# Edge features, relative-index rows and first-layer results moved in wider DMAs: pair and four-group tiles, with separate arrival semaphores for edges, indices and windows

A Trainium2 kernel in raw Bass, reviewed for correctness before it was run.

## The reference

~~~python
import numpy as np
import jax
import jax.numpy as jnp
def _softmax(x, axis=-1):
    return jax.nn.softmax(x, axis=axis)
def _gelu(x):
    return jax.nn.gelu(x, approximate=True)
def _silu(x):
    return jax.nn.silu(x)
def _sigmoid(x):
    return jax.nn.sigmoid(x)
def _layernorm(x, axis=-1, eps=1e-05):
    m = jnp.mean(x, axis=axis, keepdims=True)
    v = jnp.var(x, axis=axis, keepdims=True)
    return (x - m) / jnp.sqrt(v + eps)
def _scatter_add(tgt, idx, src, axis=0):
    return tgt.at[idx].add(src)
def _segment_sum(src, seg, n):
    return jax.ops.segment_sum(src, seg, n)
kernel_name = 'mk_gnn_resnorm_d1_gnn_r8_2c6a2f'
def setup_inputs(seed: int=0):
    np.random.seed(seed)
    _w = jnp.asarray
    def _rec_inputs():
        import jax
        import jax.numpy as jnp
        _gk = jax.random.key(seed)
        x = -0.000202 + 1 * jax.random.normal(jax.random.fold_in(_gk, 1), (6250, 128), jnp.float32)
        _s = jax.random.randint(jax.random.fold_in(_gk, 2), (50000,), 0, 6250, jnp.int32)
        _d = jax.random.randint(jax.random.fold_in(_gk, 3), (50000,), 0, 6250, jnp.int32)
        _loop = jnp.arange(6250, dtype=jnp.int32)
        src = jnp.concatenate([_s, _d, _loop])
        dst = jnp.concatenate([_d, _s, _loop])
        _o = jnp.argsort(dst, stable=True)
        src = src[_o]
        dst = dst[_o]
        edge_attr_128 = -8.16379e-05 + 0.999858 * jax.random.normal(jax.random.fold_in(_gk, 12), (106250, 128), jnp.float32)
        return (x, src, dst, edge_attr_128)
    x, src, dst, edge_attr_128 = _rec_inputs()
    def _L0_gnn_setup():
        import jax, jax.numpy as jnp
        import numpy as np
        N = 6250
        E = 100000
        D = 128
        def _egat_conv(x, e, src, dst, W_ni, W_nj, W_fij, W_node, attn):
            f = (x @ W_ni.T)[src] + (x @ W_nj.T)[dst] + e @ W_fij.T
            f = jax.nn.leaky_relu(f, negative_slope=0.2)
            score = f @ attn
            m = jax.ops.segment_max(score, dst, num_segments=N)
            a = jnp.exp(score - m[dst])
            denom = jax.ops.segment_sum(a, dst, num_segments=N)
            a = a / denom[dst]
            h = x @ W_node.T
            h_out = jax.ops.segment_sum(h[src] * a[:, None], dst, num_segments=N)
            return (h_out, f)
        if __name__ == '__main__':
            out = reference(**setup_inputs())
            print(out.shape, out.dtype)
        key = jax.random.key(seed)
        ks = jax.random.split(key, 14)
        stdv = 1.0 / np.sqrt(D)
        u = lambda k, shape: jax.random.uniform(k, shape, jnp.float32, -stdv, stdv)
        inp = {'node_feats': jax.random.normal(ks[0], (N, D), jnp.float32), 'edge_feats': jax.random.normal(ks[1], (E, D), jnp.float32), 'src': jax.random.randint(ks[2], (E,), 0, N), 'dst': jax.random.randint(ks[3], (E,), 0, N), 'W1_ni': u(ks[4], (D, D)), 'W1_nj': u(ks[5], (D, D)), 'W1_fij': u(ks[6], (D, D)), 'W1_node': u(ks[7], (D, D)), 'attn1': u(ks[8], (D,)), 'W2_ni': u(ks[9], (D, D)), 'W2_nj': u(ks[10], (D, D)), 'W2_fij': u(ks[11], (D, D)), 'W2_node': u(ks[12], (D, D)), 'attn2': u(ks[13], (D,))}
        return inp
    _L0_gnn_all = _L0_gnn_setup()
    _L0_gnn_in = {k: v for k, v in _L0_gnn_all.items() if k in ('W1_ni', 'W1_nj', 'W1_fij', 'W1_node', 'attn1', 'W2_ni', 'W2_nj', 'W2_fij', 'W2_node', 'attn2')}
    del _L0_gnn_all
    return {'x': x, 'src': src, 'dst': dst, 'edge_attr_128': edge_attr_128, 'L0_gnn_W1_ni': _L0_gnn_in['W1_ni'], 'L0_gnn_W1_nj': _L0_gnn_in['W1_nj'], 'L0_gnn_W1_fij': _L0_gnn_in['W1_fij'], 'L0_gnn_W1_node': _L0_gnn_in['W1_node'], 'L0_gnn_attn1': _L0_gnn_in['attn1'], 'L0_gnn_W2_ni': _L0_gnn_in['W2_ni'], 'L0_gnn_W2_nj': _L0_gnn_in['W2_nj'], 'L0_gnn_W2_fij': _L0_gnn_in['W2_fij'], 'L0_gnn_W2_node': _L0_gnn_in['W2_node'], 'L0_gnn_attn2': _L0_gnn_in['attn2']}
def reference(x, src, dst, edge_attr_128, L0_gnn_W1_ni, L0_gnn_W1_nj, L0_gnn_W1_fij, L0_gnn_W1_node, L0_gnn_attn1, L0_gnn_W2_ni, L0_gnn_W2_nj, L0_gnn_W2_fij, L0_gnn_W2_node, L0_gnn_attn2):
    import jax
    import jax.numpy as jnp
    def _L0_gnn_ref(node_feats, edge_feats, src, dst, W1_ni, W1_nj, W1_fij, W1_node, attn1, W2_ni, W2_nj, W2_fij, W2_node, attn2):
        import jax, jax.numpy as jnp
        import numpy as np
        N = 6250
        E = 100000
        D = 128
        def _egat_conv(x, e, src, dst, W_ni, W_nj, W_fij, W_node, attn):
            f = (x @ W_ni.T)[src] + (x @ W_nj.T)[dst] + e @ W_fij.T
            f = jax.nn.leaky_relu(f, negative_slope=0.2)
            score = f @ attn
            m = jax.ops.segment_max(score, dst, num_segments=N)
            a = jnp.exp(score - m[dst])
            denom = jax.ops.segment_sum(a, dst, num_segments=N)
            a = a / denom[dst]
            h = x @ W_node.T
            h_out = jax.ops.segment_sum(h[src] * a[:, None], dst, num_segments=N)
            return (h_out, f)
        if __name__ == '__main__':
            out = reference(**setup_inputs())
            print(out.shape, out.dtype)
        h0, h1 = _egat_conv(node_feats, edge_feats, src, dst, W1_ni, W1_nj, W1_fij, W1_node, attn1)
        h0 = jax.nn.relu(h0) + node_feats
        h1 = jax.nn.relu(h1) + edge_feats
        h0b, _ = _egat_conv(h0, h1, src, dst, W2_ni, W2_nj, W2_fij, W2_node, attn2)
        return h0b + node_feats
    x = _layernorm(x + _L0_gnn_ref(x, edge_attr_128, src, dst, L0_gnn_W1_ni, L0_gnn_W1_nj, L0_gnn_W1_fij, L0_gnn_W1_node, L0_gnn_attn1, L0_gnn_W2_ni, L0_gnn_W2_nj, L0_gnn_W2_fij, L0_gnn_W2_node, L0_gnn_attn2), axis=-1)
    return x
_drawn_inputs = setup_inputs
def setup_inputs(seed=0):
    import zlib
    import numpy as np
    out = dict(_drawn_inputs(seed))
    spreads = {}
    factors = {'edge_attr_128': 3.312,
     'L0_gnn_W1_ni': 7.857,
     'L0_gnn_W1_nj': 8.0,
     'L0_gnn_W1_fij': 8.0,
     'L0_gnn_W1_node': 6.513,
     'L0_gnn_attn1': 8.0,
     'L0_gnn_W2_ni': 3.373,
     'L0_gnn_W2_nj': 7.436,
     'L0_gnn_W2_fij': 3.044}
    for name, (base, spread) in spreads.items():
        noise = np.random.default_rng([zlib.crc32(name.encode()), seed]).standard_normal(out[name].shape)
        drawn = base * np.exp(spread * noise) if base else spread * noise
        out[name] = jnp.asarray(drawn.astype(out[name].dtype))
    for name, factor in factors.items():
        out[name] = (out[name] * factor).astype(out[name].dtype)
    return out
~~~

## The kernel before

This version passed the check below.

Parts that the change does not touch are left out, as marked.

~~~python
import concourse.bass as bass
from concourse import mybir
from contextlib import ExitStack
N, E, D = 6250, 106250, 128
P = 128
TG = 4
GC = 8
GS = 4
WIN = 42
TC = TG * GC
W = TG * P
CH = -(-E // (TC * P))
NT = CH * TC
NG = CH * GC
NS = -(-(N + P) // W)
NP = NS * W
XB = 3
BIG = 1e38
SLOPE = 0.2
EPS = 1e-5
LAG = GC + 5
NB = 121
LEAD = 56
TAIL = 256
FILL = {0: 1, 1: 2, 2: 5, 3: 3, 4: 2, 5: 1}
SORTED = "dst lies in [0, N], its padding at N"
EARLY = CH - 2
READY = EARLY * 2 * NB - LEAD
SPEC = 20
AT_END = 8
FAR = 10
LATER = (EARLY + 1) * 2 * NB - LEAD
SINGLE = [(u,) for u in range(FAR)]
PAIRS = [(u, u + 1) for u in range(FAR, SPEC, 2)]
NEAR = SINGLE + PAIRS
NEAR_AT = {j - 1: (j,) for j in range(2, len(NEAR))}
NEAR_AT[0] = (0, 1)
TILES = -(-E // P)
SHORT = NT - TILES
AIDED = (CH - XB) // XB
AID_AT = 2 * XB - 1
IN_RANGE = "src lies in [0, N)"
ROWS_AT = [5, 7, 5, 6, 7, 6, 6, 7]
# ... lines 44 to 46 left out
    return at, max(0, min(ROWS_AT[g], P - at))
class Layer:
    def __init__(self, sem, gathered, n, edges_in, proj, table, h1_out):
        self.n = n
        self.edges_in, self.proj = edges_in, proj
        self.table, self.h1_out = table, h1_out
        self.loaded = [sem(f"loaded{n}_{g}") for g in range(GS)]
        self.gathered = gathered
        self.uses_before = [(n - 1) * ((CH + XB - 1 - b) // XB) for b in range(XB)]
        self.dst_in = sem(f"dst_in{n}")
        self.xt_made = sem(f"xt_made{n}") if h1_out is not None else None
        self.xt_copied = sem(f"xt_copied{n}") if h1_out is not None else None
        self.gap_made = sem(f"gap_made{n}") if h1_out is not None else None
        self.onehot_made = sem(f"onehot_made{n}")
        self.z_made = sem(f"z_made{n}")
        self.z_scaled = sem(f"z_scaled{n}")
        self.f_made = sem(f"f_made{n}")
        self.score_made = sem(f"score_made{n}")
        self.score_copied = sem(f"score_copied{n}")
        self.h1_made = sem(f"h1_made{n}")
        self.h1_stored = [sem(f"h1_stored{n}_{g}") for g in range(GS)] if h1_out is not None else None
        self.soft_pe = sem(f"soft_pe{n}")
        self.soft_dve = sem(f"soft_dve{n}")
        self.soft_act = sem(f"soft_act{n}")
        self.a_made = sem(f"a_made{n}")
        self.num_made = sem(f"num_made{n}")
        self.num_added = sem(f"num_added{n}")
# ... lines 74 to 76 left out
        self.h_made = sem(f"h_made{n}")
        self.proj_made = sem(f"proj_made{n}") if h1_out is not None else None
        self.rows_made = sem(f"rows_made{n}")
        self.rows_copied = sem(f"rows_copied{n}") if h1_out is not None else None
        self.high = sem(f"high{n}") if h1_out is not None else None
        self.rest = sem(f"rest{n}") if h1_out is not None else None
        self.middle = sem(f"middle{n}") if h1_out is not None else None
        self.low = sem(f"low{n}") if h1_out is not None else None
        self.var_made = sem(f"var_made{n}") if h1_out is None else None
        self.std_made = sem(f"std_made{n}") if h1_out is None else None
        self.norm_made = sem(f"norm_made{n}") if h1_out is None else None
        self.out_made = sem(f"out_made{n}") if h1_out is None else None
        self.ni_copied = sem(f"ni_copied{n}") if h1_out is not None else None
        self.slab_stored = sem(f"slab_stored{n}")
        self.line_in = sem(f"line_in{n}") if h1_out is None else None
        self.rows_in = sem(f"rows_in{n}") if h1_out is None else None
        self.aided_in = sem(f"aided_in{n}") if h1_out is None else None
        self.proj_stored = sem(f"proj_stored{n}") if h1_out is not None else None
class Parts:
    def __init__(self, sem, name):
# ... lines 97 to 117 left out
def program(nc, eT, xT, xrows, idxC, idxR, idxE, dstT, dstC, dst8, ends, w_fij1, w_ni1, w_nj1, w_node1, attn1,
            w_fij2, w_ni2, w_nj2, w_node2, attn2, out):
    f32, bf16, i32 = mybir.dt.float32, mybir.dt.bfloat16, mybir.dt.int32
    ALU, ACT = mybir.AluOpType, mybir.ActivationFunctionType
    DVE_, SP_, ACT_ = mybir.EngineType.DVE, mybir.EngineType.SP, mybir.EngineType.Activation
    proj = [nc.dram_tensor(f"proj{n}", [NP, 3 * D], bf16, kind="Internal").ap() for n in (1, 2)]
    x_table = nc.dram_tensor("x_table", [NP, 2 * D], f32, kind="Internal").ap()
    h0_table = nc.dram_tensor("h0_table", [NP, 2 * D], f32, kind="Internal").ap()
    h1T = nc.dram_tensor("h1T", [NG, P, W], f32, kind="Internal").ap()
    relrow = nc.dram_tensor("relrow", [NG, W], bf16, kind="Internal").ap()
    relrow_g = nc.dram_tensor("relrow_g", [NG, W], bf16, kind="Internal").ap()
    ctx = ExitStack()
    with ctx:
        def sb(name, shape, dt=f32):
            return ctx.enter_context(nc.sbuf_tensor(name, shape, dt))
        def pb(name):
            return ctx.enter_context(nc.psum_tensor(name, [P, W], f32))
        def sem(name):
            return ctx.enter_context(nc.semaphore(name))
        ident = sb("ident", [P, P])
        iota_row = sb("iota_row", [P, P])
        iota_col = sb("iota_col", [P, 1])
        iota_win = sb("iota_win", [P, 1])
        less_win = sb("less_win", [P, 1])
        less_col = sb("less_col", [P, 1])
# ... lines 143 to 147 left out
        FIJ, NI, NJ, NODE = 0, 1, 2, 3
        dst_rows = sb("dst_rows", [TC, P], i32)
        rel_col = sb("rel_col", [P, NT], bf16)
        fits = sb("fits", [1, 4], i32)
        span = sb("span", [1, NG])
        widest = sb("widest", [1, 1])
        base_row = sb("base_row", [1, NT], i32)
        group_row = sb("group_row", [1, NG], i32)
        part_row = sb("part_row", [1, NG], i32)
        cont = sb("cont", [1, NT + 1], bf16)
        keepA = sb("keepA", [1, NT + 1], bf16)
        keepE = sb("keepE", [1, NT + 1], bf16)
        penC = sb("penC", [1, NT + 1], bf16)
        penA = sb("penA", [1, NT + 1], bf16)
        penE = sb("penE", [1, NT + 1], bf16)
        edge_in = [sb(f"edge_in{g}", [P, W]) for g in range(GS)]
        window = [sb(f"window{g}", [P, 3 * TG, P], bf16) for g in range(GS // 2)]
        stage = sb("stage", [P, 2 * P])
        line = sb("line", [1, P], i32)
        rel_bc = [sb(f"rel_bc{g}", [P, W], bf16) for g in range(GS)]
        xsrc = [sb(f"xsrc{b}", [P, TC, 2 * P]) for b in range(XB)]
        node_of = sb("node_of", [P, 4], i32)
        missing = sb("missing", [P, SPEC], i32)
        idx_slot = [sb(f"idx_slot{b}", [P, TC], i32) for b in range(XB)]
        onehot = [sb(f"onehot{s}", [P, W], bf16) for s in range(2)]
        zc = [sb(f"zc{s}", [P, W]) for s in range(2)]
        h1 = [sb(f"h1_{s}", [P, W]) for s in range(GS)]
        fT = [sb(f"fT{s}", [P, W]) for s in range(2)]
        amat = [sb(f"amat{s}", [P, TG, P]) for s in range(2)]
        numT = sb("numT", [P, NP])
        score_sb = sb("score_sb", [TC, P])
        keep = sb("keep", [TC, P + 1])
        pen = sb("pen", [TC, P + 1])
# ... lines 181 to 233 left out
        pair = [ctx.enter_context(nc.psum_tensor(f"pair{s}", [P, 2 * W], f32)) for s in range(2)]
# ... lines 235 to 238 left out
        END_F, END_B = bSM[0:1, 128:128 + TC], bSM[0:1, 160:160 + TC]
        CD = bSM[0:TC, 192:194]
        SEND_F, SEND_B = bSM[0:1, 224:224 + TC], bSM[0:1, 256:256 + TC]
        SCD = bSM[0:TC, 288:290]
        ACOL, TCOL, CCOL = bSM[:, 320:320 + TC], bSM[:, 352:352 + TC], bSM[:, 384:385]
# ... lines 244 to 284 left out
        def slabs(eng, body):
# ... lines 286 to 291 left out
            for m in range(4 + 4 * turns, NS):
                body(m, m % 2, m % 4, m // 4)
        def reached(m, first):
            return not isinstance(m, int) or m >= first
        def back(m, q, t, by):
# ... lines 297 to 325 left out
        def _(sp):
            sp.dma_start(idx_slot[0][:, :], idxC[0, :, :]).then_inc(idx_in[0], 16)
            sp.dma_start(dst8_t[:, :, :], dst8).then_inc(rel8_in, 16)
            sp.dma_start(base_all[:, :], ends[0:1, :].partition_broadcast(P)).then_inc(graph_in, 16)
            sp.dma_start(dst_col[:, :], dstT).then_inc(graph_in, 16)
            sp.dma_start(base_row[:, :], ends[0:1, :]).then_inc(graph_in, 16)
# ... lines 332 to 334 left out
            def slab_in(arrived, used):
                def body(m, s, q, t):
                    above(sp, used, m - 3)
                    sp.dma_start(slab[q], xT[:, bass.ds(m * W, W)]).then_inc(arrived[q], 16)
                return body
            def ni_out(m, q):
# ... lines 341 to 350 left out
            sp.wait_ge(rel8_made, 1)
            sp.dma_start(relrow.rearrange("(p a) w -> p (a w)", a=2),
                         rel8.rearrange("p a e -> p (a e)")).then_inc(rel_stored, 16)
            sp.dma_start(relrow_g.rearrange("(p a) w -> p (a w)", a=2),
                         rel8g.rearrange("p a e -> p (a e)")).then_inc(rel_stored, 16)
            def slab_load(L, k):
                at, nb = slab_at(k)
                if L.n == 2 and isinstance(k, int) and k == 0:
                    sp.wait_ge(L1.h_made, CH)
                above(sp, L.h_made, k)
                sp.sem_inc(sp_passed, 1)
                sp.dma_start(xslab[:, 0:2 * nb], xT[:, bass.ds(at, 2 * nb)]).then_inc(L.slab_in, 16)
            def load_edges(L, n, q, narrow):
                sp.dma_start(edge_in[q][:, :], L.edges_in[bass.ds(n, 1), :, :].rearrange(
                    "o p w -> (o p) w")).then_inc(L.loaded[q], 16)
                sp.dma_start(rel_bc[q][:, :], (relrow_g if narrow else relrow)[bass.ds(n, 1), :].partition_broadcast(P)
                             ).then_inc(L.loaded[q], 16)
            def load_layer(L, narrow):
                def first_nodes(row, at, count, most):
                    _, first = nc.values_load_multi_w_load_instructions(
                        row[0:1, bass.ds(at, count)], engines=(SP_,), min_val=0, max_val=most,
                        skip_runtime_bounds_check_because=SORTED)
                    return first
                def chunk(c, idx_to):
                    if narrow:
                        first = first_nodes(part_row, c * GC, GC, 3 * N)
                    for g in range(GC):
                        n, q = c * GC + g, g % GS
                        if narrow and g == 5 and not (isinstance(c, int) and c < 2):
                            slab_load(L, c - 2)
                        above(sp, L.z_made, n - (GS - 1))
                        if g == GS - 1 and idx_to is not None:
                            sp.dma_start(idx_slot[idx_to][:, :], idxC[bass.ds(c + 2, 1), :, :].rearrange(
                                "o p t -> (o p) t")).then_inc(idx_in[idx_to], 16)
                        if g == GC - 2:
                            if isinstance(c, int) and c == 0:
                                if L.n == 2:
                                    sp.wait_ge(L1.soft_dve, CH * 6)
                            else:
                                sp.wait_ge(L.soft_dve, (c - 1) * 6 + 1)
                            sp.dma_start(dst_rows[:, :], dstC[bass.ds(c, 1), :, :].rearrange("o t p -> (o t) p")
                                         ).then_inc(L.dst_in, 16)
                        if L.h1_out is not None:
                            above(sp, L.h1_made, n - (GS - 1))
                        if not (L.n == 2 and isinstance(c, int) and n < GS):
                            load_edges(L, n, q, narrow)
                        if narrow:
                            sp.dma_start(window[q % 2][:, q // 2, :], L.proj.rearrange("n (h d) -> (n h) d", h=3)[
                                bass.ds(first[g], P), :]).then_inc(L.loaded[q], 16)
                        else:
                            first = first_nodes(base_row, n * TG, TG, N)
                            above(sp, L.z_made, n - 1)
                            sp.sem_inc(sp_passed, 1)
                            for i in range(TG):
                                sp.dma_start(window[q % 2][:, 3 * i:3 * i + 3, :].rearrange("p h d -> p (h d)"),
                                             L.proj[bass.ds(first[i], P), :]).then_inc(L.loaded[q], 16)
                        if L.h1_out is not None and not (isinstance(c, int) and n < GS):
                            store_h1(L, n - GS, q)
                return chunk
            def store_h1(L, n, q):
                sp.wait_ge(L.h1_made, n + 1)
                sp.dma_start(L.h1_out[bass.ds(n, 1), :, :].rearrange("o p w -> (o p) w"), h1[q][:, :]
                             ).then_inc(L.h1_stored[q], 16)
            def layer(L, narrow):
                chunk = load_layer(L, narrow)
                for c in range(XB):
                    chunk(c, (c + 2) % XB if c > 0 else None)
                turns = 0 if narrow else (CH - 2 - XB) // XB
                if not narrow:
# ... lines 420 to 427 left out
                if narrow:
                    slab_load(L, CH - 2)
                if L.n == 1:
                    sp.wait_ge(L.z_made, NG)
                    for c in range(XB - 1):
                        sp.dma_start(idx_slot[c][:, :], idxC[c, :, :]).then_inc(idx_in[c], 16)
                    for n in range(NG - GS, NG):
                        store_h1(L, n, n % GS)
                    for q in range(GS):
                        sp.wait_ge(L.h1_stored[q], 16 * (NG // GS))
                    sp.wait_ge(L.num_made, EARLY * GC)
                    for part, at in zip(near_idx, (0, 2 * AT_END * P)):
                        count = min(2 * AT_END * P, SPEC * P - at)
                        sp.dma_start(part[:, 0:count], idxE[0:1, at:at + count].partition_broadcast(P)
                                     ).then_inc(near_idx_in, 16)
                    if narrow:
                        sp.wait_ge(L.slab_stored, 16 * EARLY)
                    for n in range(GS):
                        load_edges(L2, n, n, narrow)
                if narrow:
                    slab_load(L, CH - 1)
                else:
                    slab_load(L, 0)
                    with sp.Fori(1, CH - 2) as k:
                        slab_load(L, k)
# ... lines 453 to 464 left out
            sp.wait_ge(rel_stored, 32)
            either(L1)
            sp.wait_ge(pad_copied, 16)
            sp.wait_ge(L1.proj_stored, 16 * CH)
            either(L2)
            sp.wait_ge(L2.slab_stored, 16 * CH)
        @block.gpsimd
        def _(pool):
            nc.gpsimd.iota(iota_row[:, :], [[1, P]], base=0, channel_multiplier=0,
                           allow_small_or_imprecise_dtypes=True).then_inc(iota_made, 1)
            nc.gpsimd.iota(iota_col[:, :], [[0, 1]], base=0, channel_multiplier=1,
                           allow_small_or_imprecise_dtypes=True).then_inc(iota_made, 1)
            nc.gpsimd.memset(ones[:, :], 1.0).then_inc(iota_made, 1)
# ... lines 478 to 515 left out
            def gather_early():
                b = XB - 1
                pool.wait_ge(idx_in[b], (L2.uses_before[b] + 1) * 16)
                pool.wait_ge(L1.num_made, EARLY * GC)
                pool.wait_ge(L1.slab_stored, 16 * EARLY)
                for i in range(SPEC):
                    ready = READY if i < FAR else LATER
                    if i == FAR:
                        pool.wait_ge(L1.slab_stored, 16 * (EARLY + 1))
                    pool.indirect_dma_start(
                        xsrc[b][:, i, :], None, h0_table[0:ready, :],
                        bass.IndirectOffsetOnAxis(ap=idx_slot[b][:, i:i + 1], axis=0),
                        bounds_check=ready - 1, oob_is_err=False).then_inc(early_in, 16)
            layer(L1)
            gather_early()
            pool.wait_ge(L1.slab_stored, 16 * CH)
            layer(L2)
        @block.scalar
        def _(act):
# ... lines 535 to 546 left out
            for q in range(4):
                act.wait_ge(p_parts.stored[q], 16 * slot_uses[q])
            act.dma_start(proj[1][N:NP, :], proj[0][N:NP, :]).then_inc(pad_copied, 16)
            def slab_tile(k):
                return near_rows if isinstance(k, int) and k == CH - 2 else nrows
            def slab_copies(L, k):
# ... lines 553 to 556 left out
                if isinstance(k, int) and k == CH - 2:
                    act.wait_ge(L.h1_stored[0], 16 * (NG // GS))
                act.wait_ge(L.rows_made, k + 1)
                nc.scalar.copy(rows[0:nb, :, 0:P], bXT[0:nb, 0:2 * P].rearrange("p (b d) -> p b d", d=P)
# ... lines 561 to 600 left out
            def layer(L, narrow):
                def slot(c, g, front, soft, aid):
# ... lines 603 to 625 left out
                    if L.n == 1 and isinstance(c, int) and n < 2 * GC - 1:
                        copy_rows(n + 1, 1 - s)
                    if L.n == 2 and aid is not None:
                        aided_rows(*aid, c, g)
                def aided_rows(turn, u, begins, c, g):
                    if turn == 2 and g == GC - 3 and begins:
                        act.dma_start(line[:, :], idxR[bass.ds(u + 1, 1), :]).then_inc(L.line_in, 16)
                    if turn == 2 and g == GC - 2 and reached(u, 0):
                        act.wait_ge(L.rows_in, u * (16 * P) + 16 * P)
# ... lines 635 to 644 left out
                    _, rows = nc.values_load_multi_w_load_instructions(
                        line[0:1, at:at + count], engines=(ACT_,), min_val=0, max_val=N - 1,
                        skip_runtime_bounds_check_because=IN_RANGE)
                    for p, row in enumerate(rows):
                        act.dma_start(stage[at + p:at + p + 1, :], L.table[bass.ds(row, 1), :]).then_inc(L.rows_in, 16)
                def gap(c, g):
                    n, s, q = c * GC + g, g % 2, g % GS
                    act.wait_ge(L.loaded[q], (c * (GC // GS) + g // GS + 1) * (48 if narrow else 96))
                    above(act, L.z_made, n - 1)
                    nc.scalar.activation(onehot[s][:, :], rel_bc[q][:, :], ACT.Abs,
                                         bias=(less_win if narrow else less_col)[:, 0:1]).then_inc(L.gap_made, 1)
                def one_hot(c, g):
                    n, s = c * GC + g, g % 2
                    act.wait_ge(L.gap_made, n + 1)
                    nc.scalar.activation(onehot[s][:, :], onehot[s][:, :], ACT.Relu, bias=ones[:, 0:1], scale=-1.0
                                         ).then_inc(L.onehot_made, 1)
                def copy_rows(n, s):
# ... lines 662 to 680 left out
                if L.n == 2:
                    act.wait_ge(L1.slab_stored, 16 * CH)
                turn(1, True, True, (2, -1, True))
                turn(2, True, True, (0, 0, False))
# ... lines 685 to 712 left out
            def either(L):
                with act.If(fit == 1):
                    layer(L, True)
                with act.Else():
                    layer(L, False)
            either(L1)
            either(L2)
        @block.tensor
        def _(pe):
# ... lines 722 to 728 left out
                for b in range(TG):
                    last = mm(both[s][:, b, :, :], slab[q][:, b * P:b * P + P], wts[:, NI:NJ + 1, :],
                              start=True, stop=True)
                last.then_inc(p_made, 1)
            slabs(pe, project)
            def layer(L, narrow):
                ready = 48 if narrow else 96
                fij, ni = wts[:, (L.n - 1) * 4 + FIJ, :], wts[:, (L.n - 1) * 4 + NI, :]
                def transposed_rows(n):
                    b, g = n // GC, n % GC
                    pe.wait_ge(L.gathered[b][g], 16 * TG)
                    above(pe, L.xt_copied, n)
                    for i in range(TG):
                        last = tp(bXT[:, i * P:i * P + P], xsrc[b][:, g * TG + i, 0:P], ident[:, :])
                    last.then_inc(L.xt_made, 1)
                def z_sum(c, g, b, rounds):
                    x_only = L.n == 1 and isinstance(c, int) and c < 2
                    n, s, q = c * GC + g, g % 2, g % GS
                    above(pe, L.f_made if L.h1_out is None else L.h1_made, n - 1)
                    pe.wait_ge(L.loaded[q], (c * (GC // GS) + g // GS + 1) * ready)
                    mm(bZ[s][:, :], fij, edge_in[q][:, :], start=True, stop=False)
                    if x_only:
                        pe.wait_ge(L.xt_copied, n + 1)
                        mm(bZ[s][:, :], ni, xsT[s][:, :], start=False, stop=False)
                    else:
                        uses = rounds + (L.uses_before[b] + 1)
# ... lines 755 to 765 left out
                            pe.wait_ge(L.gathered[b][g], rounds * (16 * (TG - 1)) + earlier)
                        else:
                            pe.wait_ge(L.gathered[b][g], uses * (16 * TG) - 16 * short)
                        for i in range(TG):
                            mm(bZ[s][:, i * P:i * P + P], xsrc[b][:, g * TG + i, P:2 * P], ident[:, :],
                                      start=False, stop=False, is_transpose=True, skip_group_check=True)
                    pe.wait_ge(L.onehot_made, n + 1)
                    if narrow:
                        last = mm(bZ[s][:, :], window[q % 2][:, q // 2, :], onehot[s][:, :], start=False, stop=True)
                    else:
                        for i in range(TG):
                            for part in range(3):
                                mm(bZ[s][:, i * P:i * P + P], window[q % 2][:, 3 * i + part, :],
                                   onehot[s][:, i * P:i * P + P], start=False, stop=False, skip_group_check=True)
                        last = mm(bZ[s][:, :], zero_row[:, :], onehot[s][0:1, :], start=False, stop=True)
                    last.then_inc(L.z_made, 1)
                def scores(c, g):
# ... lines 783 to 819 left out
                def slab_sum(k, added):
# ... lines 821 to 824 left out
                    else:
                        above(pe, L.h_made, k)
                        if isinstance(k, int) and k == 0:
                            pe.wait_ge(L1.rows_copied, CH)
                    mm(bXT[:, 0:2 * nb], wts[:, (L.n - 1) * 4 + NODE, :], numT[:, bass.ds(at, 2 * nb)],
                       start=True, stop=True).then_inc(L.sum_made, 1)
                def slab_rest(k):
# ... lines 832 to 834 left out
                    if L.n == 2:
                        if isinstance(k, int) and k == 0:
                            pe.wait_ge(L1.low, CH)
                        above(pe, L.out_made, k)
                        for b in range(2):
# ... lines 840 to 850 left out
                def near_products(j):
                    pe.wait_ge(near_made, NEAR[j][-1] + 1)
                    if j == 0:
                        pe.wait_ge(L1.ni_copied, CH)
                        pe.wait_ge(L1.rows_copied, CH)
                        pe.wait_ge(L1.low, CH)
                    if j == 1:
                        pe.wait_ge(L1.h_made, CH)
                    if j >= 2:
                        pe.wait_ge(fixed, NEAR[j - 2][-1] + 1)
# ... lines 861 to 871 left out
                def turn(c, b, rounds, front, soft):
                    fill = FILL if isinstance(c, int) and c == CH else {}
                    for g in range(GC):
# ... lines 875 to 908 left out
                        if g in fill:
                            if g == 0:
                                pe.wait_ge(L.f_made if L.h1_out is None else L.h1_made, NG)
                            keep_busy(fill[g])
                if L.n == 1:
# ... lines 914 to 944 left out
        def _(dve):
# ... lines 946 to 980 left out
            thirds = amat[0][:, 0, 0:WIN]
            step(v.tensor_scalar(thirds, iota_row[:, 1:WIN + 1], 3.0, iota_col[:, 0:1], ALU.mult, ALU.is_le))
            step(v.tensor_reduce(iota_win[:, :], thirds, mybir.AxisListType.X, ALU.add))
            v.tensor_scalar(less_win[:, :], iota_win[:, :], -1.0, None, ALU.mult).then_inc(less_made, 1)
            v.tensor_scalar(less_col[:, :], iota_col[:, :], -1.0, None, ALU.mult).then_inc(less_made, 1)
            for h in range(4):
                at, nb = slab_at(CH - 2 + h // 2)
                v.tensor_scalar(node_of[:, h:h + 1], iota_col[:, :], float(at + h % 2 * nb), None, ALU.add
                                ).then_inc(node_made, 1)
            def project(m, s, q, t):
# ... lines 991 to 1000 left out
            v.tensor_copy(attn_at[:, :, TC - 1], attn[:, :]).then_inc(attn_made, 1)
            dve.wait_ge(fits_made, 1)
            fit = v.value_load(fits[0:1, 0:1], min_val=0, max_val=1)
            def layer(L, narrow):
                one = L.h1_out is not None
                step = Steps(dve, L.dve_step)
                ready = 48 if narrow else 96
                cols = lambda a: a[:, :].rearrange("p (n i) -> p n i", i=TG if narrow else 1)
                if L.n == 1:
                    v.tensor_tensor(cols(rel_col), cols(dst_col), cols(base_all)[:, :, 0:1].broadcast_to(
                        tuple(cols(dst_col).shape)), ALU.subtract)
                v.memset(rowC[:, :], -BIG)
                v.memset(sumC[:, :], 0.0)
# ... lines 1014 to 1029 left out
                def chain(k, at, ends_f, ends_b, from_before, row, back, pa, pe_, pc, op0, op1, last):
                    dve.wait_ge(L.soft_pe, k * 5 + at - 1)
                    v.tensor_tensor(u1[0:1, :], ends_f, pc[0:1, bass.ds(k * TC + 1, TC)], op0)
                    if from_before is None:
                        v.tensor_copy(row[0:1, 0:1], row[0:1, TC:TC + 1])
                    else:
# ... lines 1036 to 1092 left out
                def add_sums(n, s, node=None):
                    nodes = [node] if narrow else first_nodes(base_row, n * TG, TG)
                    dve.wait_ge(L.num_made, n + 1)
                    for i, node in enumerate(nodes):
                        w = WIN if narrow else P
                        win = numT[:, bass.ds(node, w)]
                        ins = v.tensor_tensor(win, win, bAG[s][:, i * P:i * P + w], ALU.add)
                        if i < len(nodes) - 1:
# ... lines 1101 to 1104 left out
                def first_nodes(row, at, count):
                    _, vals = nc.values_load_multi_w_load_instructions(
                        row[0:1, bass.ds(at, count)], engines=(DVE_,), min_val=0, max_val=N,
                        skip_runtime_bounds_check_because=SORTED)
                    return vals
                def one_hot(c, g):
                    n, s, q = c * GC + g, g % 2, g % GS
                    dve.wait_ge(L.loaded[q], (c * (GC // GS) + g // GS + 1) * ready)
                    above(dve, L.z_made, n - 1)
                    v.tensor_scalar(onehot[s][:, :], rel_bc[q][:, :], (iota_win if narrow else iota_col)[:, 0:1], None,
                                    ALU.is_equal).then_inc(L.onehot_made, 1)
                def slab_h(k):
                    at, nb = slab_at(k)
                    dve.wait_ge(L.slab_in, (k + 1) * 16)
                    dve.wait_ge(L.sum_made, k + 1)
                    above(dve, L.proj_made if one else L.rows_made, k)
# ... lines 1121 to 1156 left out
                def find_missing():
                    b = XB - 1
                    dve.wait_ge(idx_in[b], (L2.uses_before[b] + 1) * 16)
                    v.tensor_scalar(missing[:, 0:FAR], idx_slot[b][:, 0:FAR], float(READY), None, ALU.is_ge
                                    ).then_inc(missing_made, 1)
                    v.tensor_scalar(missing[:, FAR:SPEC], idx_slot[b][:, FAR:SPEC], float(LATER), None, ALU.is_ge
                                    ).then_inc(missing_made, 1)
                    dve.wait_ge(node_made, 4)
                    dve.wait_ge(near_idx_in, 32)
                    for q in range(1, GS):
                        dve.wait_ge(L1.h1_stored[q], 16 * (NG // GS))
                def make_near(j):
                    if j >= 2:
                        dve.wait_ge(fix_made, NEAR[j - 2][-1] + 1)
                    for u in NEAR[j]:
                        first = 0 if u < FAR else 2
                        shape = (P, 4 - first, P)
                        v.tensor_tensor(near[u], idx_of(u).unsqueeze(1).broadcast_to(shape),
                                        node_of[:, first:4].unsqueeze(2).broadcast_to(shape), ALU.is_equal
                                        ).then_inc(near_made, 1)
                def fill_missing(j):
# ... lines 1178 to 1184 left out
                def turn(c, front, soft):
                    static = isinstance(c, int)
                    due = lambda n: not static or 0 <= n < NG
                    begin = c * GC - LAG - 1
                    if static and not due(begin):
                        skip = min(GC, max(0, -begin))
                    else:
                        skip = 0
                    count = min(GC - skip, NG - begin - skip) if static else GC
                    nodes = [None] * GC
                    if narrow and count > 0:
# ... lines 1196 to 1198 left out
                    for g in range(GC):
                        n, s, q = c * GC + g, g % 2, g % GS
                        if not one and front and not (static and n == NG - 1):
                            one_hot(c, g + 1)
                        if not one and static and n > 0 and n in NEAR_AT:
# ... lines 1204 to 1219 left out
                            weighted_onehot(n - LAG + 1, (g - LAG + 1) % GC, True)
                        if front:
                            dve.wait_ge(L.z_scaled, n + 1)
                            above(dve, L.score_made, n - 1)
                            v.tensor_tensor(fT[s][:, :], bZ[s][:, :], zc[s][:, :], ALU.max).then_inc(L.f_made, 1)
                            if one:
                                above(dve, L.h1_stored[q], (c * (GC // GS) + g // GS) * 16)
                                v.scalar_tensor_tensor(h1[q][:, :], bZ[s][:, :], 0.0, edge_in[q][:, :],
                                                       ALU.max, ALU.add).then_inc(L.h1_made, 1)
                        if not one and static and n - 1 in NEAR_AT:
                            for j in NEAR_AT[n - 1]:
                                fill_missing(j)
                        if soft:
# ... lines 1233 to 1290 left out
            def either(L):
                with dve.If(fit == 1):
                    layer(L, True)
                with dve.Else():
                    layer(L, False)
            either(L1)
            either(L2)
STEPS = {1: 42, 2: 42}
def kernel(**inputs):
# ... lines 1300 to 1308 left out
    srcp = np.concatenate([src, np.zeros(ep - E, src.dtype)])
    dstp = np.concatenate([dst, np.full(ep - E, N, dst.dtype)])
    edgep = np.concatenate([edges, np.zeros((ep - E, D), edges.dtype)])
    xp = np.concatenate([x, np.zeros((NP - N, D), x.dtype)])
    t = np.ascontiguousarray
    arrays = {
        "eT": t(edgep.reshape(NG, W, D).transpose(0, 2, 1)),
        "xT": t(xp.T),
        "xrows": t(x),
        "idxC": t(srcp.reshape(CH, TC, P).transpose(0, 2, 1)),
        "idxR": t(srcp.reshape(CH, TC, P)[AID_AT:AID_AT + XB * AIDED:XB, TC - 1, :]),
        "idxE": t(srcp.reshape(CH, TC, P)[XB - 1, 0:SPEC].reshape(1, SPEC * P)),
        "dstT": t(dstp.reshape(NT, P).T),
        "dstC": t(dstp.reshape(CH, TC, P)),
        "dst8": t(dstp.reshape(NT // 8, 8, P)),
        "ends": t(dstp.reshape(NT, P)[:, [0, P - 1]].T),
    }
    for layer in ("1", "2"):
        for w in ("fij", "ni", "nj", "node"):
            arrays[f"w_{w}{layer}"] = t(np.asarray(inputs[f"L0_gnn_W{layer}_{w}"]).T)
        arrays[f"attn{layer}"] = t(np.asarray(inputs[f"L0_gnn_attn{layer}"]).reshape(D, 1))
    nc = bacc.Bacc("TRN2", target_bir_lowering=False, num_devices=1)
    args = {n: nc.dram_tensor(n, a.shape, _mybir.dt.from_np(a.dtype), kind="ExternalInput").ap()
            for n, a in arrays.items()}
    out = nc.dram_tensor("out", (N, D), _mybir.dt.from_np(x.dtype), kind="ExternalOutput").ap()
# ... lines 1334 to 1337 left out
~~~

## The change

The change cuts the number of DMAs that the SP queue issues per group. Edge features and the first layer's edge outputs now move two groups at a time through `edge_pair` and `h1_pair`, and the broadcast relative-index rows move four groups at a time through `rel_four`. The single `loaded` semaphore is split into `edge_pair_in`, `rel_in` and `window_in`, so each engine waits only for the data that it reads. The DRAM layouts `eT` and `h1T` are regrouped into pairs to keep each transfer contiguous per partition.

~~~diff
--- before.py
+++ after.py
@@ -49,9 +49,11 @@
     def __init__(self, sem, gathered, n, edges_in, proj, table, h1_out):
         self.n = n
         self.edges_in, self.proj = edges_in, proj
         self.table, self.h1_out = table, h1_out
-        self.loaded = [sem(f"loaded{n}_{g}") for g in range(GS)]
+        self.edge_pair_in = [sem(f"edge_pair_in{n}_{p}") for p in range(GS // 2)]
+        self.rel_in = [sem(f"rel_in{n}_{h}") for h in range(GC // GS)]
+        self.window_in = [sem(f"window_in{n}_{q}") for q in range(GS)]
         self.gathered = gathered
         self.uses_before = [(n - 1) * ((CH + XB - 1 - b) // XB) for b in range(XB)]
         self.dst_in = sem(f"dst_in{n}")
         self.xt_made = sem(f"xt_made{n}") if h1_out is not None else None
@@ -63,9 +65,9 @@
         self.f_made = sem(f"f_made{n}")
         self.score_made = sem(f"score_made{n}")
         self.score_copied = sem(f"score_copied{n}")
         self.h1_made = sem(f"h1_made{n}")
-        self.h1_stored = [sem(f"h1_stored{n}_{g}") for g in range(GS)] if h1_out is not None else None
+        self.h1_stored = [sem(f"h1_stored{n}_{p}") for p in range(GS // 2)] if h1_out is not None else None
         self.soft_pe = sem(f"soft_pe{n}")
         self.soft_dve = sem(f"soft_dve{n}")
         self.soft_act = sem(f"soft_act{n}")
         self.a_made = sem(f"a_made{n}")
@@ -122,9 +124,9 @@
     DVE_, SP_, ACT_ = mybir.EngineType.DVE, mybir.EngineType.SP, mybir.EngineType.Activation
     proj = [nc.dram_tensor(f"proj{n}", [NP, 3 * D], bf16, kind="Internal").ap() for n in (1, 2)]
     x_table = nc.dram_tensor("x_table", [NP, 2 * D], f32, kind="Internal").ap()
     h0_table = nc.dram_tensor("h0_table", [NP, 2 * D], f32, kind="Internal").ap()
-    h1T = nc.dram_tensor("h1T", [NG, P, W], f32, kind="Internal").ap()
+    h1T = nc.dram_tensor("h1T", [NG // 2, P, 2 * W], f32, kind="Internal").ap()
     relrow = nc.dram_tensor("relrow", [NG, W], bf16, kind="Internal").ap()
     relrow_g = nc.dram_tensor("relrow_g", [NG, W], bf16, kind="Internal").ap()
     ctx = ExitStack()
     with ctx:
@@ -159,20 +161,23 @@
         keepE = sb("keepE", [1, NT + 1], bf16)
         penC = sb("penC", [1, NT + 1], bf16)
         penA = sb("penA", [1, NT + 1], bf16)
         penE = sb("penE", [1, NT + 1], bf16)
-        edge_in = [sb(f"edge_in{g}", [P, W]) for g in range(GS)]
+        edge_pair = [sb(f"edge_pair{p}", [P, 2 * W]) for p in range(GS // 2)]
+        edge_in = [edge_pair[q // 2][:, q % 2 * W:(q % 2 + 1) * W] for q in range(GS)]
         window = [sb(f"window{g}", [P, 3 * TG, P], bf16) for g in range(GS // 2)]
         stage = sb("stage", [P, 2 * P])
         line = sb("line", [1, P], i32)
-        rel_bc = [sb(f"rel_bc{g}", [P, W], bf16) for g in range(GS)]
+        rel_four = [sb(f"rel_four{h}", [P, GS * W], bf16) for h in range(GC // GS)]
+        rel_bc = [rel_four[g // GS][:, g % GS * W:(g % GS + 1) * W] for g in range(GC)]
         xsrc = [sb(f"xsrc{b}", [P, TC, 2 * P]) for b in range(XB)]
         node_of = sb("node_of", [P, 4], i32)
         missing = sb("missing", [P, SPEC], i32)
         idx_slot = [sb(f"idx_slot{b}", [P, TC], i32) for b in range(XB)]
         onehot = [sb(f"onehot{s}", [P, W], bf16) for s in range(2)]
         zc = [sb(f"zc{s}", [P, W]) for s in range(2)]
-        h1 = [sb(f"h1_{s}", [P, W]) for s in range(GS)]
+        h1_pair = [sb(f"h1_pair{p}", [P, 2 * W]) for p in range(GS // 2)]
+        h1 = [h1_pair[q // 2][:, q % 2 * W:(q % 2 + 1) * W] for q in range(GS)]
         fT = [sb(f"fT{s}", [P, W]) for s in range(2)]
         amat = [sb(f"amat{s}", [P, TG, P]) for s in range(2)]
         numT = sb("numT", [P, NP])
         score_sb = sb("score_sb", [TC, P])
@@ -359,13 +364,15 @@
                     sp.wait_ge(L1.h_made, CH)
                 above(sp, L.h_made, k)
                 sp.sem_inc(sp_passed, 1)
                 sp.dma_start(xslab[:, 0:2 * nb], xT[:, bass.ds(at, 2 * nb)]).then_inc(L.slab_in, 16)
-            def load_edges(L, n, q, narrow):
-                sp.dma_start(edge_in[q][:, :], L.edges_in[bass.ds(n, 1), :, :].rearrange(
-                    "o p w -> (o p) w")).then_inc(L.loaded[q], 16)
-                sp.dma_start(rel_bc[q][:, :], (relrow_g if narrow else relrow)[bass.ds(n, 1), :].partition_broadcast(P)
-                             ).then_inc(L.loaded[q], 16)
+            def load_edges(L, m, p):
+                sp.dma_start(edge_pair[p][:, :], L.edges_in[bass.ds(m, 1), :, :].rearrange(
+                    "o p w -> (o p) w")).then_inc(L.edge_pair_in[p], 16)
+            def load_rel(L, m, h, narrow):
+                fours = (relrow_g if narrow else relrow).rearrange("(m a) w -> m (a w)", a=GS)
+                sp.dma_start(rel_four[h][:, :], fours[bass.ds(m, 1), :].partition_broadcast(P)
+                             ).then_inc(L.rel_in[h], 16)
             def load_layer(L, narrow):
                 def first_nodes(row, at, count, most):
                     _, first = nc.values_load_multi_w_load_instructions(
                         row[0:1, bass.ds(at, count)], engines=(SP_,), min_val=0, max_val=most,
@@ -389,29 +396,33 @@
                             else:
                                 sp.wait_ge(L.soft_dve, (c - 1) * 6 + 1)
                             sp.dma_start(dst_rows[:, :], dstC[bass.ds(c, 1), :, :].rearrange("o t p -> (o t) p")
                                          ).then_inc(L.dst_in, 16)
-                        if L.h1_out is not None:
-                            above(sp, L.h1_made, n - (GS - 1))
-                        if not (L.n == 2 and isinstance(c, int) and n < GS):
-                            load_edges(L, n, q, narrow)
+                        ahead_of = L.n == 2 and isinstance(c, int) and n < GS
+                        if g % GS == 0 and not ahead_of:
+                            load_rel(L, c * (GC // GS) + g // GS, g // GS, narrow)
+                        if g % 2 == 1:
+                            if L.h1_out is not None:
+                                above(sp, L.h1_made, n - (GS - 1))
+                            if not ahead_of:
+                                load_edges(L, c * (GC // 2) + g // 2, q // 2)
                         if narrow:
                             sp.dma_start(window[q % 2][:, q // 2, :], L.proj.rearrange("n (h d) -> (n h) d", h=3)[
-                                bass.ds(first[g], P), :]).then_inc(L.loaded[q], 16)
+                                bass.ds(first[g], P), :]).then_inc(L.window_in[q], 16)
                         else:
                             first = first_nodes(base_row, n * TG, TG, N)
                             above(sp, L.z_made, n - 1)
                             sp.sem_inc(sp_passed, 1)
                             for i in range(TG):
                                 sp.dma_start(window[q % 2][:, 3 * i:3 * i + 3, :].rearrange("p h d -> p (h d)"),
-                                             L.proj[bass.ds(first[i], P), :]).then_inc(L.loaded[q], 16)
-                        if L.h1_out is not None and not (isinstance(c, int) and n < GS):
-                            store_h1(L, n - GS, q)
+                                             L.proj[bass.ds(first[i], P), :]).then_inc(L.window_in[q], 16)
+                        if L.h1_out is not None and g % 2 == 1 and not (isinstance(c, int) and n < GS):
+                            store_h1(L, n - GS, q // 2, c * (GC // 2) + g // 2 - GS // 2)
                 return chunk
-            def store_h1(L, n, q):
+            def store_h1(L, n, p, m):
                 sp.wait_ge(L.h1_made, n + 1)
-                sp.dma_start(L.h1_out[bass.ds(n, 1), :, :].rearrange("o p w -> (o p) w"), h1[q][:, :]
-                             ).then_inc(L.h1_stored[q], 16)
+                sp.dma_start(L.h1_out[bass.ds(m, 1), :, :].rearrange("o p w -> (o p) w"), h1_pair[p][:, :]
+                             ).then_inc(L.h1_stored[p], 16)
             def layer(L, narrow):
                 chunk = load_layer(L, narrow)
                 for c in range(XB):
                     chunk(c, (c + 2) % XB if c > 0 else None)
@@ -430,21 +441,22 @@
                 if L.n == 1:
                     sp.wait_ge(L.z_made, NG)
                     for c in range(XB - 1):
                         sp.dma_start(idx_slot[c][:, :], idxC[c, :, :]).then_inc(idx_in[c], 16)
-                    for n in range(NG - GS, NG):
-                        store_h1(L, n, n % GS)
-                    for q in range(GS):
-                        sp.wait_ge(L.h1_stored[q], 16 * (NG // GS))
+                    for n in range(NG - GS + 1, NG, 2):
+                        store_h1(L, n, n % GS // 2, n // 2)
+                    for p in range(GS // 2):
+                        sp.wait_ge(L.h1_stored[p], 16 * (NG // GS))
                     sp.wait_ge(L.num_made, EARLY * GC)
                     for part, at in zip(near_idx, (0, 2 * AT_END * P)):
                         count = min(2 * AT_END * P, SPEC * P - at)
                         sp.dma_start(part[:, 0:count], idxE[0:1, at:at + count].partition_broadcast(P)
                                      ).then_inc(near_idx_in, 16)
                     if narrow:
                         sp.wait_ge(L.slab_stored, 16 * EARLY)
-                    for n in range(GS):
-                        load_edges(L2, n, n, narrow)
+                    load_rel(L2, 0, 0, narrow)
+                    for p in range(GS // 2):
+                        load_edges(L2, p, p)
                 if narrow:
                     slab_load(L, CH - 1)
                 else:
                     slab_load(L, 0)
@@ -647,12 +659,13 @@
                         skip_runtime_bounds_check_because=IN_RANGE)
                     for p, row in enumerate(rows):
                         act.dma_start(stage[at + p:at + p + 1, :], L.table[bass.ds(row, 1), :]).then_inc(L.rows_in, 16)
                 def gap(c, g):
+                    c, g = (c + 1, 0) if g == GC else (c, g)
                     n, s, q = c * GC + g, g % 2, g % GS
-                    act.wait_ge(L.loaded[q], (c * (GC // GS) + g // GS + 1) * (48 if narrow else 96))
+                    act.wait_ge(L.rel_in[g // GS], (c + 1) * 16)
                     above(act, L.z_made, n - 1)
-                    nc.scalar.activation(onehot[s][:, :], rel_bc[q][:, :], ACT.Abs,
+                    nc.scalar.activation(onehot[s][:, :], rel_bc[g][:, :], ACT.Abs,
                                          bias=(less_win if narrow else less_col)[:, 0:1]).then_inc(L.gap_made, 1)
                 def one_hot(c, g):
                     n, s = c * GC + g, g % 2
                     act.wait_ge(L.gap_made, n + 1)
@@ -731,9 +744,9 @@
                               start=True, stop=True)
                 last.then_inc(p_made, 1)
             slabs(pe, project)
             def layer(L, narrow):
-                ready = 48 if narrow else 96
+                ready = 16 if narrow else 16 * TG
                 fij, ni = wts[:, (L.n - 1) * 4 + FIJ, :], wts[:, (L.n - 1) * 4 + NI, :]
                 def transposed_rows(n):
                     b, g = n // GC, n % GC
                     pe.wait_ge(L.gathered[b][g], 16 * TG)
@@ -744,9 +757,9 @@
                 def z_sum(c, g, b, rounds):
                     x_only = L.n == 1 and isinstance(c, int) and c < 2
                     n, s, q = c * GC + g, g % 2, g % GS
                     above(pe, L.f_made if L.h1_out is None else L.h1_made, n - 1)
-                    pe.wait_ge(L.loaded[q], (c * (GC // GS) + g // GS + 1) * ready)
+                    pe.wait_ge(L.edge_pair_in[q // 2], (c * (GC // GS) + g // GS + 1) * 16)
                     mm(bZ[s][:, :], fij, edge_in[q][:, :], start=True, stop=False)
                     if x_only:
                         pe.wait_ge(L.xt_copied, n + 1)
                         mm(bZ[s][:, :], ni, xsT[s][:, :], start=False, stop=False)
@@ -768,8 +781,9 @@
                             pe.wait_ge(L.gathered[b][g], uses * (16 * TG) - 16 * short)
                         for i in range(TG):
                             mm(bZ[s][:, i * P:i * P + P], xsrc[b][:, g * TG + i, P:2 * P], ident[:, :],
                                       start=False, stop=False, is_transpose=True, skip_group_check=True)
+                    pe.wait_ge(L.window_in[q], (c * (GC // GS) + g // GS + 1) * ready)
                     pe.wait_ge(L.onehot_made, n + 1)
                     if narrow:
                         last = mm(bZ[s][:, :], window[q % 2][:, q // 2, :], onehot[s][:, :], start=False, stop=True)
                     else:
@@ -1003,9 +1017,8 @@
             fit = v.value_load(fits[0:1, 0:1], min_val=0, max_val=1)
             def layer(L, narrow):
                 one = L.h1_out is not None
                 step = Steps(dve, L.dve_step)
-                ready = 48 if narrow else 96
                 cols = lambda a: a[:, :].rearrange("p (n i) -> p n i", i=TG if narrow else 1)
                 if L.n == 1:
                     v.tensor_tensor(cols(rel_col), cols(dst_col), cols(base_all)[:, :, 0:1].broadcast_to(
                         tuple(cols(dst_col).shape)), ALU.subtract)
@@ -1107,12 +1120,13 @@
                         row[0:1, bass.ds(at, count)], engines=(DVE_,), min_val=0, max_val=N,
                         skip_runtime_bounds_check_because=SORTED)
                     return vals
                 def one_hot(c, g):
+                    c, g = (c + 1, 0) if g == GC else (c, g)
                     n, s, q = c * GC + g, g % 2, g % GS
-                    dve.wait_ge(L.loaded[q], (c * (GC // GS) + g // GS + 1) * ready)
+                    dve.wait_ge(L.rel_in[g // GS], (c + 1) * 16)
                     above(dve, L.z_made, n - 1)
-                    v.tensor_scalar(onehot[s][:, :], rel_bc[q][:, :], (iota_win if narrow else iota_col)[:, 0:1], None,
+                    v.tensor_scalar(onehot[s][:, :], rel_bc[g][:, :], (iota_win if narrow else iota_col)[:, 0:1], None,
                                     ALU.is_equal).then_inc(L.onehot_made, 1)
                 def slab_h(k):
                     at, nb = slab_at(k)
                     dve.wait_ge(L.slab_in, (k + 1) * 16)
@@ -1162,10 +1176,10 @@
                     v.tensor_scalar(missing[:, FAR:SPEC], idx_slot[b][:, FAR:SPEC], float(LATER), None, ALU.is_ge
                                     ).then_inc(missing_made, 1)
                     dve.wait_ge(node_made, 4)
                     dve.wait_ge(near_idx_in, 32)
-                    for q in range(1, GS):
-                        dve.wait_ge(L1.h1_stored[q], 16 * (NG // GS))
+                    for p in range(GS // 2):
+                        dve.wait_ge(L1.h1_stored[p], 16 * (NG // GS))
                 def make_near(j):
                     if j >= 2:
                         dve.wait_ge(fix_made, NEAR[j - 2][-1] + 1)
                     for u in NEAR[j]:
@@ -1222,9 +1236,9 @@
                             dve.wait_ge(L.z_scaled, n + 1)
                             above(dve, L.score_made, n - 1)
                             v.tensor_tensor(fT[s][:, :], bZ[s][:, :], zc[s][:, :], ALU.max).then_inc(L.f_made, 1)
                             if one:
-                                above(dve, L.h1_stored[q], (c * (GC // GS) + g // GS) * 16)
+                                above(dve, L.h1_stored[q // 2], (c * (GC // GS) + g // GS) * 16)
                                 v.scalar_tensor_tensor(h1[q][:, :], bZ[s][:, :], 0.0, edge_in[q][:, :],
                                                        ALU.max, ALU.add).then_inc(L.h1_made, 1)
                         if not one and static and n - 1 in NEAR_AT:
                             for j in NEAR_AT[n - 1]:
@@ -1311,9 +1325,9 @@
     edgep = np.concatenate([edges, np.zeros((ep - E, D), edges.dtype)])
     xp = np.concatenate([x, np.zeros((NP - N, D), x.dtype)])
     t = np.ascontiguousarray
     arrays = {
-        "eT": t(edgep.reshape(NG, W, D).transpose(0, 2, 1)),
+        "eT": t(edgep.reshape(NG // 2, 2 * W, D).transpose(0, 2, 1)),
         "xT": t(xp.T),
         "xrows": t(x),
         "idxC": t(srcp.reshape(CH, TC, P).transpose(0, 2, 1)),
         "idxR": t(srcp.reshape(CH, TC, P)[AID_AT:AID_AT + XB * AIDED:XB, TC - 1, :]),
~~~

## The check

The check is the build for the chip, then a run in the instruction-level simulator with its race detector on. The run must end, and the outputs must be finite and agree with the reference within bounds. The ways it can end:

A. it passes
B. a data race: two accesses to the same memory (SBUF, PSUM or DRAM) that nothing orders, a PSUM bank conflict among them
C. a semaphore race: a wait that different increments can meet, or an increment or clear that is not ordered with a wait and can change what the wait sees
D. deadlock or hang: instructions wait on each other for ever, whether the build finds the cycle, the simulator stops, or the run times out
E. NaN or inf turns up in an output or on the way
F. wrong values: finite, but they differ from the reference by more than the check allows
G. a read of memory that was never written or still holds another tile's data, or an access out of bounds
H. the build refuses the kernel: no space, an operand or instruction that the hardware rules do not allow, or a check of the builder such as low-precision accumulation
I. the chip stops the program with an error

## The review, before the run

The sizes are CH = 26, GC = 8, GS = 4 and NG = 208, so there are 104 pairs and 52 fours.

**Edge pairs.**
- SP writes pair `q // 2` at odd `g`, after `above(sp, L.z_made, n - (GS - 1))`. In layer 1 it also waits `above(sp, L.h1_made, n - (GS - 1))`.
- With n odd, the old contents are groups n-5 and n-4. A count of n-3 covers both, for the PE read and for the DVE read in `scalar_tensor_tensor`.
- PE waits `(c * (GC // GS) + g // GS + 1) * 16`, which is one DMA per pair slot per four groups.
- DVE's read of `edge_in` is ordered through `z_made` and then `z_scaled`.

**Relative rows.**
- `rel_four[h]` is rewritten once per chunk. For h = 0 the wait is z_made ≥ 8c+5 of the previous chunk, whose groups 8c..8c+3 are the old contents. For h = 1 it is z_made ≥ 8c+1, which covers the old groups up to 8c-1.
- z follows `onehot_made`, so ACT (layer 1) and DVE (layer 2) have finished reading.
- Waits are `(c + 1) * 16` against one increment of 16 per chunk.
- The look-ahead call with g = 8 becomes (c+1, 0). Parity and n are unchanged. A call with g above 8 would index out of range, but the visible DVE call uses `g + 1` only.

**Windows.** `ready` is 16 (narrow) or 64 (four DMAs, wide). The slot reuse waits are unchanged.

**h1 stores.**
- `store_h1` at odd n waits for h1_made ≥ n-3, so both halves of the pair at n-5 and n-4 are written.
- The DRAM index `c * 4 + g // 2 - 2` matches that pair.
- The tail stores n = 205 (p 0, m 102) and n = 207 (p 1, m 103). Each semaphore therefore ends at 52 × 16 = 832, which equals `16 * (NG // GS)` in every wait.
- The unchanged ACT wait on `h1_stored[0]` now covers h1[0] and h1[1]. `find_missing` waits for both pairs, so the reused h1 space stays guarded.
- DVE's wait of k × 16 before overwriting a half allows only one store in flight per semaphore.

**Layer boundary.** SP waits for z_made = 208 and for both stored counts before `load_rel(L2, 0, 0, narrow)` and the two `load_edges`. Layer 2 skips n < 4 through `ahead_of`, so nothing is loaded twice or missed. The `h1T` reads follow completed writes.

**Deadlock.**
- Edges for an even group now arrive one SP iteration later, which asks for z of group n-3.
- In the wide path, iteration n+1 issues the pair before its window wait, so z(n) never waits on itself.
- At g = 5 in the narrow path, `slab_load(L, c - 2)` now precedes the edges of group 4 as well as group 5. It needs the h of slab c-3.
- That would close a cycle only if DVE made slab c-3 after the front of group 4 in turn c. The 13-group lag puts the last sums for that slab around g = 5 of turn c-1, so its h should come well before. The exact place is in omitted lines.
- The tail stores already sat behind z_made = NG, so the wider first store adds no new condition for ACT.

**Layouts.** `eT` as (104, 128, 1024) puts the even group in columns 0..511, matching `edge_in`. The view `(m a) w -> m (a w)` with a = 4 matches `rel_bc[g]`. Each edge matmul still has 512 columns. Arithmetic is unchanged.

**Space.** `rel_four` takes 8 KiB per partition where `rel_bc` took 4 KiB. The visible SBUF tensors come to roughly 188 KiB. The Trainium skill's SBUF page gives about 208 KiB usable on trn2, so the hidden allocations must fit in about 20 KiB. The code already reuses buffers, which suggests little slack. Semaphores grow by six.

The least trusted place is the extra 4 KiB of SBUF, together with omitted lines that may use `h1`, `rel_bc` or `ready` in the old form. The slab load at g = 5 comes next.

Chances: A 73%, B 5%, C 2%, D 6%, E 1%, F 3%, G 2%, H 7%, I 1%.

Forecast: A.

## The result

The version passed the check. It also gave the right result on a Trainium2 chip.

## Which parts matter

Each of these was run through the same check:

- the change without its part at lines 1111 to 1315 (from `n, s, q = c * GC + g, g % 2, g % GS`) of the kernel before: was refused by the build ("AssertionError: in_.size() = 65536, out.size() = 131072 in_.shape = (128, 512), out.shape = (128, 1024) /   line 471, in either: layer(L, True) /   line 428, in layer: chunk(c, (c + 2) % XB if c > 0 else None)")

## Why

The change holds because each wider transfer is issued late enough to cover every group in its old tile, and every count was rescaled with the number of DMAs. `above` is defined in lines left out. Below it is read as a wait for at least the given count.

**Reuse of an edge pair.** SP reaches `load_edges(L, c * (GC // 2) + g // 2, q // 2)` only at odd `g`. It has then passed `above(sp, L.z_made, n - (GS - 1))`.
- For odd n the old tile holds groups n-5 and n-4, and a count of n-3 means groups 0 to n-4 are done. The margin is exact.
- Layer 1 also waits on `h1_made` to n-3, which covers DVE's read of `edge_in`.
- If the load moved to even `g` under the same wait, the old pair would be n-4 and n-3, and group n-3 could still be in use. That would be a race (not run).

**Reuse of the index rows.** Half 0 is reloaded at n = 8c, after z_made reaches 8c-3. Its old groups end at 8c-5. Half 1 is reloaded at n = 8c+4, after 8c+1. Its old groups end at 8c-1. PE waits on `onehot_made` before its last products, so z_made also shows that ACT or DVE has read the rows.

**Look-ahead.** `c, g = (c + 1, 0) if g == GC else (c, g)` keeps the half and the trip number in step. Without it, g = 8 would index past the two entries of `rel_in`, and past the eight of `rel_bc`, while the program is built. Keeping `rel_bc[q]` would be worse: groups 4 to 7 would read half 0 (neither run).

**Counts.** Each edge pair semaphore gains 16 per four groups, and PE waits for `(c * (GC // GS) + g // GS + 1) * 16`. Each `rel_in` gains 16 per chunk against `(c + 1) * 16`. A window gains 16, or 64 in the wide path, which matches `ready = 16 if narrow else 16 * TG`. The tail stores n = 205 and n = 207, so each `h1_stored` ends at 52 × 16 = `16 * (NG // GS)`.

**Stores.** `store_h1` at odd n waits for h1_made of n-3, so groups n-5 and n-4 are written. It stores them at `c * (GC // 2) + g // 2 - GS // 2`, which is that pair's row. DVE waits for the previous store of the pair before writing either half.

**Layouts.** The one partial run decides here. Without the part from line 1111 to 1315, the build stopped with `in_.shape = (128, 512), out.shape = (128, 1024)`. `eT` was still 512 columns wide per group while `edge_pair` takes 1024. The host reshape to `NG // 2, 2 * W` is therefore necessary. That run says nothing about the other lines of the same part, because the build ended at the shape.

**Space.** The index tiles grow from 4 to 8 KiB per partition. The finished build shows that they fit.

**Not settled.**
- `fit` picks the narrow or the wide layer at run time, and the result does not say which one ran. Both were built, but the other branch's timing and values were not exercised.
- In the narrow path, group 4's edges now come after `slab_load(L, c - 2)`, which waits for h of slab c-3. The lines that place that h within DVE's turn are left out. If the narrow branch ran, the run shows no cycle there, but the reading alone does not prove it.
- No run shows whether the wider DMAs are faster.

## On a chip

The run on a Trainium2 chip gave the right result, which is evidence for those inputs and for the branch they select, not a proof for every timing. One hazard to look for is a wait met by part of a later DMA's increments, which the Trainium skill's page "DMA: Bandwidth & Descriptors" reports from hardware. The check counts a wait that different increments can meet as a semaphore race, and this version passed it. In the code, each of the new semaphores has at most one transfer in flight, except in the wide window load, where the wait takes the full 64 of its four.

## The review in hindsight

The forecast was right. The deciding step was to work the reuse waits with numbers: "A count of n-3 covers both, for the PE read and for the DVE read". The same was done for both halves of `rel_four` and for the final 832 on each store semaphore. It also matched `eT` to the new tile shape, the one place that a partial run shows to be necessary.

One argument is weaker than it reads: "iteration n+1 issues the pair before its window wait, so z(n) never waits on itself." The window wait in iteration n+1 is for a count of n, which groups 0 to n-1 already give. It does not include z(n). Issuing the pair after that wait would be later, but would not close this cycle, so the order of the lines is not what prevents it.

The note that look-ahead calls above 8 would index out of range was left half open, with only the DVE call checked. The finished build settles it: `rel_bc` has eight entries, so a larger value would have stopped the build. The space doubt was fairly kept small and is settled by the build. The slab load at g = 5 was rightly named as unproven from the visible lines.

## What to carry to other kernels

When a transfer is widened to several groups, check that the tile, the DRAM layout or view and any host reshape agree. Here the old edge layout against the new tile was refused by the build, while the index rows needed only a new view of the same DRAM tensor. Then recount every wait: the reuse wait must cover every reader of the last group in the old tile, and the arrival count must match the new number of DMAs per slot. Keep one semaphore for each in-flight slot, as the skill's DMA page advises, and wait for the full count.
